# A change to a kernel

A Trainium2 kernel in raw Bass. Each change is traced through the code before it is run; then its result is given, and at the end why.

## The inputs

From the reference program:

~~~python
kernel_name = 'mk_conv_preact_d4_conv_nchw128_r4_88e4a0'
~~~

The reference program's inputs, by name, type and shape:

~~~text
x: float32 [16, 32, 32, 32]
L0_conv_router_w: float32 [128, 8]
L0_conv_w1: float32 [8, 128, 512]
L0_conv_w2: float32 [8, 256, 128]
L1_conv_w_om: float32 [27, 32, 3, 3]
L1_conv_b_om: float32 [27]
L1_conv_w: float32 [32, 32, 3, 3]
L1_conv_b: float32 [32]
L1_conv_gamma: float32 [32]
L1_conv_beta: float32 [32]
L1_conv_bn_mean: float32 [32]
L1_conv_bn_var: float32 [32]
L2_conv_W_enc: float32 [32, 256]
L2_conv_b_enc: float32 [256]
L2_conv_log_dt: float32 [256]
L2_conv_A_log_real: float32 [256, 4]
L2_conv_A_imag: float32 [256, 4]
L2_conv_C_real: float32 [256, 4]
L2_conv_C_imag: float32 [256, 4]
L2_conv_D: float32 [256]
L2_conv_W_glu: float32 [256, 512]
L2_conv_b_glu: float32 [512]
L2_conv_ln_gamma: float32 [256]
L2_conv_ln_beta: float32 [256]
L2_conv_W_dec: float32 [256, 32]
L2_conv_b_dec: float32 [32]
L3_conv_dw_w: float32 [32, 1, 7, 7]
L3_conv_dw_b: float32 [32]
L3_conv_ln_g: float32 [32]
L3_conv_ln_b: float32 [32]
L3_conv_w1: float32 [128, 32]
L3_conv_b1: float32 [128]
L3_conv_w2: float32 [32, 128]
L3_conv_b2: float32 [32]
L3_conv_ls: float32 [32]
~~~

## The kernel

This version passes the check below. Parts that the changes do not touch are left out, as marked.

~~~python
from contextlib import ExitStack
import numpy as np
import concourse.bass as bass
from concourse import mybir
B, C, H, W = 16, 32, 32, 32
P = 128
GI = P // C
NS = B // GI
HW = H * W
HALF = 512
EPS = 1e-5
PT = 2
NE = 8
HID = 256
TOK = (H // PT) * (W // PT)
D0 = C * PT * PT
KK = 9
OMC = 3 * GI * KK
PW = W + 2
TQ = 9
TROWS = TQ * P
TPARTS = (TQ + 1) // 2
TRING = 2
PADLEN = 1200
NT = HW // P
NJ = HALF // P
GRING = 4
DM = 256
NB2 = DM // P
NST = 4
LM = 16
JJ = 4
UL = LM + HW + 4
K7 = 7
DRING = HALF // P
ALL = tuple(range(GI))
PASSES = ((0, (0,)), (0, (1,)), (0, (2, 3)), (1, ALL), (2, ALL), (3, ALL))
SPLIT = 3
def last_pass(s):
    return s + SPLIT - 1
def sums(s):
    bunches = ((0,), (1,), (2, 3)) if s == 0 else ((0, 1), (2, 3))
    return [(images, n) for images in bunches for n in range(2)]
def summed(s, m):
    return sum(len(sums(i)) for i in range(s)) + m
def tiles(s):
    return [(g, n * NJ + j, m) for m, (images, n) in enumerate(sums(s)) for j in range(NJ) for g in images]
TILES = [tiles(s) for s in range(NS)]
def last_tile(s, m):
    return max(t for t, tile in enumerate(TILES[s]) if tile[2] == m)
def place_in(s, m, g):
    images = sums(s)[m][0]
    return images.index(g) if len(images) > 1 else m % 2
def used(a, u):
    return sum(len(units(i)) // PAIR * (PAIR - 1) for i in range(a)) + u // PAIR * (PAIR - 1) + u % PAIR + 1
def part(a, h):
    return a * 2 + h if a < SPLIT else SPLIT + a
GROUPS = ((ALL,), (ALL,), (ALL,), ((0, 1), (2, 3)))
TAIL = 1
CUT = 16
FOLDED = NS - 1
FROWS = H // 2 + 6
def group_of(s):
    return min(s, FOLDED)
def halves(s):
    return range(2) if s < FOLDED else range(1)
def images_of(s):
    return ALL if s < FOLDED else GROUPS[FOLDED][s - FOLDED]
def nth(s, n):
    return 2 * min(s, FOLDED) + max(s - FOLDED, 0) + n
PE_TAPS = (3, 3, 11, 0, 21)
FROM = 1
PW3 = W + K7 - 1
F32 = mybir.dt.float32
I32 = mybir.dt.int32
U32 = mybir.dt.uint32
ALU = mybir.AluOpType
ACT = mybir.ActivationFunctionType
AX = mybir.AxisListType
def columns(fields):
    at, out = 0, {}
    for name, n in fields:
        out[name] = (at, at + n)
        at += n
    return out, at
PARAMS, NPARAM = columns([
    ("l1_b", 1), ("l1_gamma", 1), ("l1_beta", 1), ("l1_mean", 1), ("l1_var", 1), ("b_dec", 1),
    ("dw_b", 1), ("ln3_g", 1), ("ln3_b", 1), ("b2", 1), ("ls", 1), ("dw", K7 * K7), ("b1", 1),
    ("b_enc", NB2), ("log_dt", NB2), ("a_real", NB2 * NST), ("a_imag", NB2 * NST),
    ("c_real", NB2 * NST), ("c_imag", NB2 * NST), ("d", NB2), ("b_glu", 2 * NB2),
    ("ln2_g", NB2), ("ln2_b", NB2), ("w_enc_t", NB2 * C), ("b_om", OMC), ("router", NE),
])
CONSTS, NCONST = columns([
    ("ident", P), ("image_row", GI * KK), ("mean32", P), ("mean256", C),
    ("rank", NE),
])
WEIGHTS, NWEIGHT = columns([
    ("w_om", KK * OMC), ("w_dcn", 3 * C), ("w_glu", NB2 * 2 * DM), ("w_dec", NB2 * C),
    ("w1_3", GI * P), ("w2_3", C),
])
def tiles_of(t):
    return range(2 * t, min(2 * t + 2, TQ))
def tiles_in(slot, t=TPARTS):
    return sum(len(tiles_of(i)) for i in range(slot, t, TRING))
class Banks:
    def __init__(self, full, free, plan):
        self.full, self.free = full, free
        self.where, count = {}, {}
        for name, bank in plan:
            self.where[name] = (bank, count.get(bank, 0))
            count[bank] = count.get(bank, 0) + 1
    def bank(self, *name):
        return self.where[name][0]
    def vacant(self, eng, *name):
        b, k = self.where[name]
        eng.wait_ge(self.free[b], FROM + k)
    def filled(self, eng, *name):
        b, k = self.where[name]
        eng.wait_ge(self.full[b], FROM + k + 1)
    def read(self, eng, *name):
        b, k = self.where[name]
        eng.wait_ge(self.free[b], FROM + k + 1)
class Chain:
    def __init__(self, eng, sem):
        self.eng, self.sem, self.n = eng, sem, 0
    def did(self, op):
        op.then_inc(self.sem, 1)
        self.n += 1
        return self.n
    def wait(self, n=None):
        self.eng.wait_ge(self.sem, self.n if n is None else n)
    def then(self, op):
        self.did(op)
        self.wait()
    def restart(self):
        self.wait()
        self.eng.sem_clear(self.sem)
        self.n = 0
def bunches(a):
    images = PASSES[a][1]
    return [images[i:i + 2] for i in range(0, len(images), 2)]
def units(a):
    return [(images, e, h) for images in bunches(a) for e in range(NE) for h in range(2)]
PAIR = NE * 2
def shares_done(a, i):
    return sum(len(units(k)) // 2 for k in range(a)) + i
def closes(s):
    return [(images, n) for images in GROUPS[s] for n in range(2)]
def parts_of(s):
    return [(n, g) for images, n in closes(s) for g in images]
def unit(s, c):
    return parts_of(s)[c]
def slot(s, c):
    return c % GI
def close_of(s, c):
    n, g = unit(s, c)
    return [q for q, (images, m) in enumerate(closes(s)) if m == n and g in images][0]
def closing(s, q):
    return [c for c in range(2 * GI) if close_of(s, c) == q]
def closed(s, q):
    return sum(len(closes(i)) for i in range(s)) + q
def heads_done(s, i):
    return sum(len(GROUPS[k]) for k in range(s)) + i
class Turns:
    def __init__(self):
        self.at = {}
    def next(self, banks):
        k = self.at.get(banks, 0)
        self.at[banks] = k + 1
        return banks[k % len(banks)]
def bank_plan():
    plan, turns = [], Turns()
    for step in range(-1, NS + 1):
        alone = step <= 0
        small, head = ((0, 1, 5, 6, 7), (0, 1, 2, 5, 6, 7)) if alone else ((0, 1), (0, 1, 2))
        third = (5, 6, 7) if step < NS - 1 else (5, 6, 7, 0, 1, 2)
        def use(banks, *names):
            plan.extend((name, turns.next(banks)) for name in names)
        for kind, *k in order(step):
            if kind == "l0_route":
                use((2,), ("router", k[0]))
            elif kind == "l0_gates":
                use(small, ("turned", k[0]))
            elif kind == "l0_unit":
                a, u = k
                if u < len(units(a)):
                    use(small, ("gate", a, u), ("value", a, u))
                if u and (u - 1) % PAIR == 0:
                    use((2,), ("out", a, (u - 1) // PAIR))
            elif kind == "s4d":
                use(head, *(("turned_k", i) for i in range(3)))
            elif kind == "decoder":
                use(head, ("colmean",), ("constant",))
            elif kind == "l1_conv":
                use(head, *(("omc", k[0], n) for n in k[1]))
            elif kind == "l1_om":
                use(head, *(("om", k[0], n) for n in k[1]))
            elif kind == "l1_table":
                use(head, ("table", *k))
            elif kind == "turn":
                use((3,), ("sampled", *k))
            elif kind == "dcn":
                use((3,), ("dcn", *k))
            elif kind == "l2_y":
                use(third, ("y", *k))
            elif kind == "l2_g":
                use(third, ("gb", *k), ("ga", *k))
            elif kind == "l2_z":
                use(third, ("z", *k))
            elif kind == "l2_close":
                use(third, *((x, *k) for x in ("mu", "sq", "dec")))
            elif kind == "l3_head" and PE_TAPS[k[0]]:
                use(third, *(("tap", k[0], n) for n in halves(k[0])))
            elif kind == "l3_sum":
                use(third, *(("mu3", k[0], n) for n in halves(k[0])))
            elif kind == "l3_center":
                use(third, *(("sq3", k[0], n) for n in halves(k[0])))
            elif kind == "l3_mlp":
                use(third, *(("hid", *k, g) for g in range(GI)), ("mlp", *k))
    return plan
def units_a(a):
    return [("l0_gates", a), ("l0_gated", a)] + [("l0_unit", a, u) for u in range(len(units(a)) + 1)]
def head_a(a):
    parts = [("l1_norm", a)]
    if a < SPLIT:
        parts += [("l1_conv", a, (0,)), ("l1_table", a, 0), ("l1_table", a, 1), ("l1_om", a, (0,)), ("l1_index", a, (0,))]
        parts += [("l1_table", a, t) for t in range(2, TPARTS)]
        parts += [("l1_share", a, (0,)), ("l1_conv", a, (1,)), ("l1_om", a, (1,)), ("l1_index", a, (1,))]
        return parts + [("l1_share", a, (1,))]
    parts += [("l1_conv", a, (0, 1)), ("l1_table", a, 0), ("l1_om", a, (0, 1)), ("l1_table", a, 1)]
    parts += [("l1_index", a, (0, 1)), ("l1_table", a, 2), ("l1_share", a, (0, 1))]
    return parts + [("l1_table", a, t) for t in range(3, TPARTS)]
def order_b(s):
    parts = []
    for t in range(NT * GI + 1):
        if t:
            parts.append((t, "turn", s, t - 1))
            m = TILES[s][t - 1][2]
            if t - 1 == last_tile(s, m):
                parts.append((t, "dcn", s, m))
        if t < NT * GI:
            parts.append((t, "sample", s, t))
    return parts
def order_l2(s, lo, hi):
    cs = [c for q in range(2 * lo, 2 * hi) for c in closing(s, q)]
    parts, due = [("l2_y", s, cs[0], d) for d in range(NB2)], []
    for i, c in enumerate(cs):
        for d in range(NB2):
            if i + 1 < len(cs):
                parts.append(("l2_y", s, cs[i + 1], d))
            parts.append(("l2_g", s, c, d))
        parts += due
        parts += [("l2_z", s, c, d) for d in range(NB2)]
        q = close_of(s, c)
        due = [(kind, s, q) for kind in ("l2_close", "l2_var", "l2_end")] if c == closing(s, q)[-1] else []
    return parts, due
def order_l3(s):
    parts = [("l3_head", s)]
    mine = K7 * K7 - PE_TAPS[s]
    done = 0
    for t in range(mine):
        parts.append(("tap", s, t))
        while done < (t + 1) * PE_TAPS[s] // mine:
            parts.append(("pe_tap", s, mine + done))
            done += 1
    parts += [("l3_sum", s), ("l3_center", s), ("l3_scale", s)]
    return parts + [(kind, s, n) for n in halves(s) for kind in ("l3_mlp", "l3_add")]
WEIGHT = dict(l2_y=3.5, l2_g=3.5, l2_z=1, l2_close=3, l0_unit=2.6, tap=1.4, pe_tap=1, l3_sum=4, l3_center=4, l3_scale=3,
              l3_mlp=6, l1_conv=8)
def spread(parts, places):
    out, parts = [], list(parts)
    for lo, hi, n in places:
        some, parts = parts[:n], parts[n:]
        total, at = sum(WEIGHT.get(x[0], 1) for x in some), 0
        for x in some:
            w = WEIGHT.get(x[0], 1)
            out.append((lo + (at + w / 2) * (hi - lo) / total, *x))
            at += w
    assert not parts
    return out
def heads(s):
    return [("l0_head", s), ("l0_spread", s), ("l0_route", s)]
def order(step):
    last = NS - 1
    if step < 0:
        parts = heads(0) + units_a(0) + [("load_conv",), ("l0_collect", 0), ("l0_tail", 0)] + head_a(0)
        parts.insert(parts.index(("l1_share", 0, (0,))), ("s4d",))
        return parts
    if step == NS:
        parts, due = order_l2(last, TAIL, len(GROUPS[last]))
        rest, close = order_l2(last, 0, TAIL)
        third = order_l3(FOLDED)
        beside = spread(parts[2:], [(0, 10, len(parts) - 2)])
        beside += spread(third, [(0.1, 0.3, 1), (0.4, 7, K7 * K7), (7.4, 10, len(third) - 1 - K7 * K7)])
        beside = [x[1:] for x in sorted(beside, key=lambda x: x[0])]
        return [("l2_head", last, 1)] + rest[CUT:] + parts[:2] + close + beside + due + order_l3(FOLDED + 1)
    parts = [(t, *x) for t, *x in order_b(step)]
    def put(more, *places):
        nonlocal parts
        parts += spread(more, places if len(places) > 1 else [(*places[0], len(more))])
    if step == 0:
        put(units_a(1), (0, 2.5))
        put([("l0_collect", 1)], (2.5, 2.6))
        put([("l0_tail", 1)] + head_a(1), (3.2, 5.5))
        put(units_a(2), (5.6, 11.0))
        put([("l0_collect", 2)], (11.0, 11.1))
        put([("l0_tail", 2)] + head_a(2), (11.9, 15.0))
        put([("decoder",)], (15.1, 15.2))
        put(heads(1), (15.3, 16.3))
        put(units_a(3), (16.3, 22.5))
    if step in (1, 2):
        a = last_pass(step + 1)
        put(units_a(a), (0, 3, 4), (3, 16, 7), (16, 22.5, len(units_a(a)) - 11))
    if step < last:
        a = last_pass(step + 1)
        put([("l0_collect", a)], (22.6, 22.7))
        put([("l0_tail", a)] + head_a(a), (23.9, 24.2, 2), (24.8, 29, len(head_a(a)) - 1))
    if step < last - 1:
        put(heads(step + 2), (29.1, 29.2, 1), (29.2, 29.3, 1), (30.5, 30.6, 1))
    def layer3(s, lo, hi):
        put(order_l3(s), (lo, lo + .5, 1), (lo + .5, hi - 2.5, K7 * K7), (hi - 2, hi + .8, 7))
    if step in (1, 2):
        put([("l2_head", step - 1, 0)], (0, 1))
        put(sum(order_l2(step - 1, 0, 1), []), (3, 16))
        layer3(step - 1, 16, 31)
    if step == last:
        put([("l2_head", last - 1, 0)], (0, 1))
        put(sum(order_l2(last - 1, 0, 1), []), (1.2, 14))
        layer3(last - 1, 14, 22.2)
        put([("l2_head", last, 0)], (16.9, 17))
        put(order_l2(last, 0, TAIL)[0][:CUT], (23.1, 31.9))
    return [x[1:] for x in sorted(parts, key=lambda x: x[0])]
def build(nc, x, w1, w2, w_enc, params, consts, weights, places, out):
    x_v = x.rearrange("(s b) c h w -> (b c) s (h w)", s=NS)
    out_v = out.rearrange("(s b) c h w -> (b c) s (h w)", s=NS)
    table = nc.dram_tensor("corner_table", (2 * GI * TROWS, 2 * C), F32, kind="Internal").ap()
    corners = table
    gates = nc.dram_tensor("gate_of_token", (8 * NE, P), F32, kind="Internal").ap()
    with ExitStack() as ctx:
        def sb(name, shape, dt=F32):
            return ctx.enter_context(nc.sbuf_tensor(name, shape, dt))
        def sem(name):
            return ctx.enter_context(nc.semaphore(name))
        psum = [ctx.enter_context(nc.psum_tensor(f"bank{b}", [P, HALF], F32)) for b in range(8)]
        full = [sem(f"bank{b}_full") for b in range(8)]
        free = [sem(f"bank{b}_free") for b in range(8)]
        B0 = B1 = B2 = Banks(full, free, bank_plan())
        par = sb("par", [P, NPARAM])
        cst = sb("cst", [P, NCONST])
        wts = sb("wts", [P, NWEIGHT])
        w1_sb = sb("w1_sb", [P, NE, 4, P])
        w2_sb = sb("w2_sb", [P, NE, 2, P])
        wenc = sb("wenc", [P, DM])
        def prm(name):
            a, b = PARAMS[name]
            return par[:, a:b]
        def con(name):
            a, b = CONSTS[name]
            return cst[:, a:b]
        def wt(name):
            a, b = WEIGHTS[name]
            return wts[:, a:b]
        ident = con("ident")
        w_om = wt("w_om").rearrange("p (k m) -> p k m", k=KK)
        w_dcn = wt("w_dcn").rearrange("p (b m) -> p b m", b=3)
        w_glu = wt("w_glu").rearrange("p (k m) -> p k m", k=NB2)
        w1_3 = wt("w1_3").rearrange("p (g m) -> p g m", g=GI)
        X = sb("X", [P, NS, HW])
        bst = sb("bst", [P, 4, 2, 6])
        mv = sb("mv", [P, 4, 2])
        std = sb("std", [P, 4])
        rs = sb("rs", [P, 4])
        epst = sb("epst", [P, 1])
        b2ls = sb("b2ls", [P, 1])
        rb = sb("rb", [P, GI, NB2, HALF])
        sqb = sb("sqb", [P, GI, NB2, HALF])
        xp = sb("xp", [P, GI, TOK])
        xpf = xp[:, :, :].rearrange("p g n -> p (g n)")
        lg = sb("lg", [P, 8, NE])
        m1 = sb("m1", [P, 8])
        oh = sb("oh", [P, 8, NE])
        oh2 = sb("oh2", [P, 8, NE])
        gate = sb("gate", [P, 8, NE])
        he = sb("he", [P, 2, HALF])
        xg = sb("xg", [P, 2, HALF])
        xn0 = xg[:, :, :].rearrange("p i n -> p (i n)")
        patches = xn0[:, :].rearrange("p (a b n) -> p a b n", a=PT, b=PT)
        xpad = sb("xpad", [P, PADLEN])
        bb = sb("bb", [P, NT, OMC])
        NK = GI * KK
        NXY = 2 * NK
        cw = [sb(f"cw{i}", [P, NT, NK, 4]) for i in range(2)]
        oms = [t[:, :, :, :].rearrange("p t k a -> p (t k a)")[:, 0:NT * OMC].rearrange("p (t m) -> p t m", t=NT)
               for t in cw]
        def om(a):
            return oms[1 if a < SPLIT else PASSES[a][0] % 2]
        def turned(a):
            return cw[1 if a < SPLIT else PASSES[a][0] % 2][0:8 * NE, :, :, :]\
                .rearrange("p t k a -> p (t k a)")[:, 0:P]
        def share(a, i):
            buf = sqb[:, 0] if a <= SPLIT else tb[:, :, :, :, :].rearrange("p r i g e -> p r (i g e)")
            return buf[:, i % 2]
        fl = sb("fl", [P, NT, 2 * NK])
        fi = fl[:, :, :].bitcast(I32)
        fr = sb("fr", [P, NT, 2 * NK])
        mk, mk1 = (xg[:, i, 0:NT * NK].rearrange("p (t k) -> p t k", t=NT) for i in range(2))
        idx = [sb(f"idx{i}", [P, NT, NK], U32) for i in range(2)]
        rowoff = sb("rowoff", [P, 1])
        tb = sb("tb", [P, TRING, 2, GI, 2 * C])
        gt = sb("gt", [P, GRING, KK, 4, C])
        sm = sb("sm", [P, 2, 3 * P])
        st = sb("st", [P, 2, 3, HALF])
        flat = rb[:, :, :, :].rearrange("p g d n -> p (g d n)")
        cells = TQ * 2 * C
        first = [flat[:, images[0] * cells:(images[-1] + 1) * cells].rearrange("p (t g e) -> p t g e", t=TQ, g=len(images))
                 for s, images in PASSES[:SPLIT]]
        omt = he[:, :, :].rearrange("p i n -> p (i n)")
        oT = [t[:, :, :].rearrange("p t k -> p (t k)")[:, 0:HALF] for t in (fl, fr)]
        sc1 = sb("sc1", [P, 1])
        bi1 = sb("bi1", [P, 1])
        u4 = sb("u4", [P, GI, UL])
        wk = sb("wk", [P, JJ, NB2, P])
        corr = sb("corr", [LM, NB2, P])
        yg = sb("yg", [P, 2, NB2, HALF])
        tg = sb("tg", [P, 2, HALF])
        ae = sb("ae", [P, 2, HALF])
        xn2s = (sqb[:, GI - 1].rearrange("p d n -> p (d n)"), xn0)
        def xn2(s):
            return xn2s[1 if s == NS - 1 else 0]
        musq = sb("musq", [P, HALF])
        var2 = sb("var2", [P, HALF])
        hb_glu = sb("hb_glu", [P, 2 * NB2])
        wdp = sb("wdp", [P, NB2, C])
        wg2 = tg[:, 0, 0:NB2 * C].rearrange("p (d c) -> p d c", d=NB2)
        dconst = sb("dconst", [P, 1])
        dt_t = sb("dt_t", [P, NB2])
        gflat = gt[:, :, :, :, :].rearrange("p g k a c -> p (g k a c)")
        nv = NB2 * NST * LM
        vr = gflat[:, 0:nv].rearrange("p (d n l) -> p d n l", d=NB2, n=NST)
        vi = gflat[:, nv:2 * nv].rearrange("p (d n l) -> p d n l", d=NB2, n=NST)
        kw = gflat[:, 2 * nv:2 * nv + NB2 * LM * C].rearrange("p (d l s) -> p d l s", d=NB2, l=LM)
        at = 2 * nv + NB2 * LM * C
        v1, v2 = (gflat[:, at + i * nv // 2:at + (i + 1) * nv // 2]
                  .rearrange("p (d n l) -> p d n l", d=NB2, n=NST) for i in range(2))
        at += nv
        kr, cum, cor = (gflat[:, at + a * NB2 * LM:at + b * NB2 * LM].rearrange("p (i d l) -> p i d l", d=NB2, l=LM)
                        for a, b in ((0, 4), (4, 6), (6, 7)))
        cor = cor[:, 0]
        at += 7 * NB2 * LM
        s4 = {}
        for n in ("ea ar am ra zr zi hr hi t1 t2 t3 t4 wr wi er ei cr ci").split():
            s4[n] = gflat[:, at:at + NB2 * NST].rearrange("p (d n) -> p d n", d=NB2)
            at += NB2 * NST
        cb15 = sb("cb15", [P, NB2])
        xp3 = sb("xp3", [P, PW3 * PW3])
        rbf = rb[:, :, :, :].rearrange("p g d n -> p (g d n)")
        sqf = sqb[:, :, :, :].rearrange("p g d n -> p (g d n)")
        ya = rbf[:, 0:2 * HW].rearrange("p (i n) -> p i n", i=2)
        yc, ysq = sqf[:, 0:HW], sqf[:, HW:2 * HW]
        hg = yg[:, :, :, :].rearrange("p a d n -> p (a d) n")
        t3 = (musq, var2)
        diag = musq[:, :].rearrange("p (i m) -> p i m", i=DRING)
        w1f = w1_sb[:, :, :, :].rearrange("p e b m -> p (e b m)")
        w2f = w2_sb[:, :, :, :].rearrange("p e b m -> p (e b m)")
        ya_f = w1f[:, 0:2 * HALF].rearrange("p (i n) -> p i n", i=2)
        yc_f, ysq_f = w1f[:, 2 * HALF:3 * HALF], w1f[:, 3 * HALF:4 * HALF]
        x_f = [w1f[:, (4 + i) * HALF:(5 + i) * HALF] for i in range(2)]
        xp3_f = w1f[:, 6 * HALF:6 * HALF + FROWS * PW3]
        hg_f = w2f[:, 0:GI * HALF].rearrange("p (g n) -> p g n", g=GI)
        diag_f = xpf[:, 0:DRING * P].rearrange("p (i m) -> p i m", i=DRING)
        def ya_(s):
            return ya if s < FOLDED else ya_f
        def yc_(s, n):
            return yc[:, n * HALF:(n + 1) * HALF] if s < FOLDED else yc_f
        def ysq_(s, n):
            return ysq[:, n * HALF:(n + 1) * HALF] if s < FOLDED else ysq_f
        def hg_(s):
            return hg if s < FOLDED else hg_f
        def t3_(s, n):
            return t3[n][:, :] if s < FOLDED else ya_f[:, 1]
        def diag_(s):
            return diag if s < FOLDED else diag_f
        xpad_v = xpad[:, 0:PW * PW].rearrange("p (y x) -> p y x", y=PW)
        xp3_v = xp3[:, :].rearrange("p (y x) -> p y x", y=PW3)
        xp3_fv = xp3_f.rearrange("p (y x) -> p y x", y=FROWS)
        def window(s, t, n=None):
            if s >= FOLDED:
                return xp3_fv[:, t // K7:t // K7 + H // 2, t % K7:t % K7 + W]
            y0, rows_ = (0, H) if n is None else (n * (H // 2), H // 2)
            return xp3_v[:, y0 + t // K7:y0 + t // K7 + rows_, t % K7:t % K7 + W]
        names = """x0_in x_in par_in wts_in w_in0 w_in1 table_zero zeros_set exp_done a_inv eps_set s1_std
            s4_done wg_done k_there dec_there
            var_ready0 var_ready1 var_ready2 var_ready3 std_ready0 std_ready1 std_ready2 std_ready3
            xn0_ready xp_in o_in max_ready exp_ready gate_ready gate_out patch_ready he_used
            xpad_ready om_ready mask_ready idx_ready smp_ready relu_done
            u_ready glu_done sq_ready ln2_ready rstd2_ready x2_added
            xp3_ready y3_ready diag_ready diag_used ysq_ready rstd3_ready yz_ready yn_ready x3_ready fold_in x_fold_in out_done
            dve_chain act_chain pool_chain held""".split()
        S = {n: sem(n) for n in names}
        first_out = sem("first_out")
        share_in = [sem(f"share_in{i}") for i in range(2)]
        table_out = [sem(f"table_out{t}") for t in range(TRING)]
        u_in = [sem(f"u_in{g}") for g in range(GI)]
        gathered = [sem(f"gathered{i}") for i in range(GRING)]
        block = ctx.enter_context(nc.Block())
        def rows(images):
            return slice(images[0] * C, (images[-1] + 1) * C)
        def span(a, halves):
            images = PASSES[a][1]
            return halves[0], slice(halves[0] * NJ, (halves[-1] + 1) * NJ), slice(images[0] * KK, (images[-1] + 1) * KK)
        def summed_up(eng, s, n):
            if PE_TAPS[s]:
                B2.read(eng, "tap", s, n)
            else:
                eng.wait_ge(S["y3_ready"], sum(len(halves(i)) for i in range(s) if not PE_TAPS[i]) + n + 1)
        def tokens(buf, images):
            return buf[:, images[0] * TOK:(images[-1] + 1) * TOK]
        def spread_share(eng, a, i):
            images, e, h = units(a)[2 * i]
            n = len(images) * TOK // P
            some = bass.AP(gates.tensor, (images[0] * (TOK // P) * NE + e) * P, [[0, P], [NE * P, n], [1, P]])
            eng.dma_start(share(a, i)[:, 0:n * P].rearrange("p (t n) -> p t n", t=n), some).then_inc(share_in[i % 2], 16)
        def spread_patches(eng, s, images):
            for dy in range(PT):
                eng.wait_ge(S["xn0_ready"], s * PT + dy + 1)
                for dx in range(PT):
                    for g in images:
                        at = (dy * PT + dx) * C
                        eng.dma_start(xp[at:at + C, g], patches[g * C:(g + 1) * C, dy, dx]).then_inc(S["xp_in"], 16)
        def collect_patches(eng, a, images):
            for i in range(len(bunches(a))):
                B0.read(eng, "out", a, i)
            for g in images:
                i = [i for i, bunch in enumerate(bunches(a)) if g in bunch][0]
                k = (g - bunches(a)[i][0]) * TOK
                for dy in range(PT):
                    for dx in range(PT):
                        at = (dy * PT + dx) * C
                        eng.dma_start(patches[g * C:(g + 1) * C, dy, dx], oT[i][at:at + C, k:k + TOK])\
                           .then_inc(S["o_in"], 16)
        def run(eng, parts, end=None):
            for step in range(-1, NS + 1):
                for name, *args in order(step):
                    if name in parts:
                        parts[name](*args)
                if end:
                    end()
        @block.sync
        def _(sp):
            sp.dma_start(X[:, 0], x_v[:, 0]).then_inc(S["x0_in"], 16)
            sp.dma_start(par[:, :], params).then_inc(S["par_in"], 16)
            sp.dma_start(cst[:, :], consts).then_inc(S["par_in"], 16)
            for started in u_in + table_out:
                sp.sem_inc(started, FROM)
            tables = table.rearrange("(h g q p) e -> h q p g e", h=2, g=GI, p=P)
            def loads():
                sp.dma_start(wts[:, :], weights).then_inc(S["wts_in"], 16)
                sp.dma_start(bb[:, :, :].rearrange("p t m -> p (t m)"), places).then_inc(S["wts_in"], 16)
                sp.dma_start(wenc[:, :], w_enc).then_inc(S["wts_in"], 16)
                sp.dma_start(X[:, 1:NS], x_v[:, 1:NS]).then_inc(S["x_in"], 16)
                sp.wait_ge(S["zeros_set"], 1)
                for t in range(TQ):
                    sp.dma_start(tables[1, t], tb[:, 0, 0]).then_inc(S["table_zero"], 16)
                    sp.dma_start(tables[0, t][:, 1:GI], tb[:, 0, 0, 1:GI]).then_inc(S["table_zero"], 16)
            def l0_spread(s):
                if s:
                    B0.filled(sp, "out", last_pass(s - 1), len(bunches(last_pass(s - 1))) - 1)
                spread_patches(sp, s, ALL if s else ALL[0::2])
                if s == 0:
                    loads()
            def l0_gates(a):
                B0.read(sp, "turned", a)
                if a:
                    for loaded in share_in:
                        sp.wait_ge(loaded, 16 * shares_done(a, 0) // 2)
                sp.dma_start(gates, turned(a)).then_inc(S["gate_out"], 16)
                if a > SPLIT:
                    for i in range(TRING):
                        sp.wait_ge(table_out[i], FROM + 16 * PASSES[a - 1][0] * tiles_in(i))
                sp.wait_ge(S["gate_out"], 16 * (a + 1))
                if a:
                    sp.wait_ge(S["patch_ready"], shares_done(a, 0))
                for i in range(2):
                    spread_share(sp, a, i)
            def l0_unit(a, u):
                if u == len(units(a)) or u % 2:
                    return
                if u // 2 + 2 < len(units(a)) // 2:
                    sp.wait_ge(S["patch_ready"], shares_done(a, u // 2 + 1))
                    spread_share(sp, a, u // 2 + 2)
            def l0_collect(a):
                collect_patches(sp, a, PASSES[a][1])
            def l1_table(a, t):
                s, images = PASSES[a]
                if a < SPLIT:
                    B0.read(sp, "table", a, t)
                    if a and t == 0:
                        sp.wait_ge(S["table_zero"], 16 * 2 * TQ)
                    for q in tiles_of(t):
                        sp.dma_start(tables[0, q][:, images[0]:images[-1] + 1], first[a][:, q]).then_inc(first_out, 16)
# ... lines 601 to 604 left out
                for q in tiles_of(t):
                    sp.dma_start(tables[s % 2, q], tb[:, t % TRING, q % 2]).then_inc(table_out[t % TRING], 16)
            def l2_head(s, i):
                sp.wait_ge(S["u_ready"], heads_done(s, i) + 1)
                if s and i == 0:
                    B2.filled(sp, "z", s - 1, 2 * GI - 1, NB2 - 1)
                for g in GROUPS[s][i]:
                    for j in range(JJ):
                        sp.dma_start(u4[j * C:(j + 1) * C, g, LM + j:LM + j + HW],
                                     xn2(s)[g * C:(g + 1) * C, :]).then_inc(u_in[g], 16)
            def l3_head(s):
                if s < FOLDED:
                    return
                r = rows(images_of(s))
# ... lines 619 to 622 left out
                for n in range(2):
                    sp.dma_start(x_f[s - FOLDED][n * 2 * C:(n + 1) * 2 * C], X[r, FOLDED, n * HALF:(n + 1) * HALF])\
                      .then_inc(S["x_fold_in"], 16)
            def l3_add(s, n):
                sp.wait_ge(S["x3_ready"], nth(s, n) + 1)
                if s >= FOLDED:
                    for half in range(2):
                        sp.dma_start(out_v[rows(images_of(s)), FOLDED, half * HALF:(half + 1) * HALF],
                                     x_f[s - FOLDED][half * 2 * C:(half + 1) * 2 * C]).then_inc(S["out_done"], 16)
                    return
                sp.dma_start(out_v[:, s, n * HALF:(n + 1) * HALF],
                             X[:, s, n * HALF:(n + 1) * HALF]).then_inc(S["out_done"], 16)
            run(sp, dict(l0_spread=l0_spread, l0_gates=l0_gates, l0_unit=l0_unit, l0_collect=l0_collect, l1_table=l1_table, l2_head=l2_head, l3_head=l3_head, l3_add=l3_add))
            sp.wait_ge(S["out_done"], 16 * 2 * (NS + 1))
        @block.gpsimd
        def _(pool):
# ... lines 639 to 643 left out
            pool.memset(rowoff[:, :], 0.0)
            pool.memset(tb[:, :, :, :, :], 0.0).then_inc(S["zeros_set"], 1)
            def mul(o, a, b):
                ch.did(pool.tensor_tensor(o, a, b, ALU.mult))
            def add(o, a, b, op=ALU.add):
                ch.did(pool.tensor_tensor(o, a, b, op))
            def cmul(ore, oim, ar, ai, br, bi, ta, tb_):
                mul(ta[0], ar, br)
                mul(ta[1], ai, bi)
                mul(tb_[0], ar, bi)
                mul(tb_[1], ai, br)
                ch.wait()
                add(ore, ta[0], ta[1], ALU.subtract)
                add(oim, tb_[0], tb_[1])
                ch.wait()
            q = {n: t[:, :, :] for n, t in s4.items()}
            ta, tb_ = (q["t1"], q["t2"]), (q["t3"], q["t4"])
            pool.wait_ge(S["a_inv"], 1)
            pool.wait_ge(S["par_in"], 32)
# ... lines 663 to 768 left out
        def _(act):
# ... lines 770 to 796 left out
            def root(layer, n, images=ALL):
                r = rows(images)
                act.wait_ge(S[f"var_ready{layer}"], n)
                act.activation(std[r, layer:layer + 1], mv[r, layer, 1:2], ACT.Sqrt, bias=epst[r, :])\
                   .then_inc(S[f"std_ready{layer}"], 1)
            def l0_route(s):
                act.wait_ge(S["max_ready"], s + 1)
                act.activation(lg[:, :, :], lg[:, :, :], ACT.Exp).then_inc(S["exp_ready"], 1)
            def l0_result(a, i):
                B0.filled(act, "out", a, i)
                w = len(bunches(a)[i]) * TOK
                act.activation(oT[i][:, 0:w], psum[2][:, 0:w], ACT.Copy).then_inc(free[2], 1)
# ... lines 809 to 823 left out
            def l0_spread(s):
                if s == 0:
                    spread_patches(act, s, ALL[1::2])
            def l0_collect(a):
                l0_result(a, len(bunches(a)) - 1)
            def l1_conv(a, halves):
                for n in halves:
                    b = B0.bank("omc", a, n)
                    B0.filled(act, "omc", a, n)
                    act.activation(omt[0:OMC, n * HALF:(n + 1) * HALF], psum[b][0:OMC, :], ACT.Copy)\
                       .then_inc(free[b], 1)
            def l1_table(a, t):
# ... lines 836 to 846 left out
                act.wait_ge(table_out[t % TRING], FROM + 16 * ((s - 1) * tiles_in(t % TRING) + tiles_in(t % TRING, t)))
                to = tb[:, t % TRING, 0:n].rearrange("p i g (a c) -> p a (i g) c", a=2)
                act.activation(to, got.rearrange("p a i g c -> p a (i g) c"), ACT.Copy).then_inc(free[b], 1)
            def l1_index(a, halves):
                h, ts_, ks = span(a, halves)
                act.wait_ge(S["om_ready"], part(a, h) + 1)
                act.activation(mk[:, ts_, ks], om(a)[:, ts_, 2 * NK + ks.start:2 * NK + ks.stop], ACT.Tanh, scale=0.5)\
                   .then_inc(S["mask_ready"], 1)
# ... lines 855 to 863 left out
            def dcn(s, m):
                r = rows(sums(s)[m][0])
                b = B1.bank("dcn", s, m)
                B1.filled(act, "dcn", s, m)
                act.activation(psum[b][r, :], psum[b][r, :], ACT.Relu, bias=bi1[r, :], scale=sc1[r, :])\
                   .then_inc(S["relu_done"], 1)
            def l2_y(s, c, d):
                b = B2.bank("y", s, c, d)
                B2.filled(act, "y", s, c, d)
                if c >= 2:
                    B2.filled(act, "ga", s, c - 2, NB2 - 1)
                act.activation(yg[:, c % 2, d], psum[b][:, :], ACT.Gelu_apprx_tanh,
                               bias=cb15[:, d:d + 1]).then_inc(free[b], 1)
# ... lines 877 to 887 left out
            def l2_z(s, c, d):
                B2.read(act, "z", s, c, d)
                if c >= GI:
                    B2.filled(act, "sq", s, close_of(s, c - GI))
                elif s:
                    B2.filled(act, "mlp", s - 1, 1)
                act.activation(sqb[:, slot(s, c), d], rb[:, slot(s, c), d], ACT.Square).then_inc(S["sq_ready"], 1)
            def l2_close(s, q):
                images, n = closes(s)[q]
                r = rows(images)
                b = B2.bank("mu", s, q)
                B2.filled(act, "mu", s, q)
                act.wait_ge(S["x2_added"], FROM + closed(s, q))
                act.activation(musq[r, :], psum[b][r, :], ACT.Square).then_inc(free[b], 1)
            def l2_end(s, q):
                images, n = closes(s)[q]
                r = rows(images)
                B2.read(act, "sq", s, q)
                act.activation(var2[r, :], var2[r, :], ACT.Ln, bias=epst[r, :]).then_inc(S["ln2_ready"], 1)
                act.wait_ge(S["ln2_ready"], closed(s, q) + 1)
                act.activation(var2[r, :], var2[r, :], ACT.Exp, scale=-0.5).then_inc(S["rstd2_ready"], 1)
            def pe_tap(s, t):
                i = t - (K7 * K7 - PE_TAPS[s])
                if i == 0 and s < FOLDED:
                    act.wait_ge(S["x2_added"], FROM + closed(s + 1, 0))
                if i >= DRING:
                    act.wait_ge(S["diag_used"], FROM + sum(max(k - 1, 0) for k in PE_TAPS[:s]) + i - DRING + 1)
                act.activation(diag_(s)[:, i % DRING], ident, ACT.Copy, scale=prm("dw")[:, t:t + 1])\
                   .then_inc(S["diag_ready"], 1)
# ... lines 917 to 927 left out
            def l3_scale(s):
                for n in halves(s):
                    act.wait_ge(S["yz_ready"], nth(s, n) + 1)
                    act.activation(yc_(s, n), yc_(s, n), ACT.Identity, scale=prm("ln3_g"), bias=prm("ln3_b"))\
                       .then_inc(S["yn_ready"], 1)
            def l3_mlp(s, n):
                for g in range(GI):
                    B2.filled(act, "hid", s, n, g)
                    if n and g == 0:
                        B2.filled(act, "mlp", s, 0)
                    b = B2.bank("hid", s, n, g)
                    act.activation(hg_(s)[:, g], psum[b][:, :], ACT.Gelu_apprx_tanh, bias=prm("b1"))\
                       .then_inc(free[b], 1)
            def l3_add(s, n):
                b = B2.bank("mlp", s, n)
                B2.filled(act, "mlp", s, n)
                act.activation(t3_(s, n), psum[b][:, :], ACT.Identity, bias=b2ls[:, :], scale=prm("ls"))\
                   .then_inc(free[b], 1)
            run(act, dict(s4d=s4d, l0_head=lambda s: root(0, s + 1), l0_spread=l0_spread, l0_route=l0_route,
                          l0_unit=l0_unit, l0_collect=l0_collect, l1_norm=lambda a: root(1, a + 1, PASSES[a][1]), l1_conv=l1_conv, l1_table=l1_table,
                          l1_index=l1_index, turn=turn, dcn=dcn, l2_head=lambda s, i: root(2, heads_done(s, i) + 1, GROUPS[s][i]), l2_y=l2_y, l2_g=l2_g, l2_z=l2_z,
                          l2_close=l2_close, l2_end=l2_end, l3_head=lambda s: root(3, s + 1, images_of(s)), pe_tap=pe_tap,
                          l3_center=l3_center, l3_scale=l3_scale, l3_mlp=l3_mlp, l3_add=l3_add))
        @block.vector
        def _(dve):
# ... lines 953 to 991 left out
            def load_conv():
                dve.wait_ge(S["wts_in"], 48)
                dve.wait_ge(S["x_in"], 16)
                ch.did(tt(bb[:, :, :], bb[:, :, :], prm("b_om").unsqueeze(1).to_broadcast([P, NT, OMC]), ALU.add))
# ... lines 996 to 1005 left out
            def l0_head(s):
                mean, r = norm(s, 0, s + 1)
                grid = X[:, s].rearrange("p (h a w b) -> p a b h w", h=H // PT, a=PT, b=PT)
                for dy in range(PT):
                    ts(patches[:, dy].rearrange("p b (h w) -> p b h w", h=H // PT), grid[:, dy], mean, r,
                       ALU.subtract, ALU.mult).then_inc(S["xn0_ready"], 1)
# ... lines 1012 to 1015 left out
                def over(v):
                    return v[:, :].unsqueeze(2).to_broadcast([P, 8, NE])
# ... lines 1018 to 1020 left out
                def first_max(o, src):
                    ch.then(dve.tensor_reduce(m1[:, :], src, AX.X, ALU.max))
                    ch.then(tt(o, src, over(m1), ALU.is_equal))
                    ch.then(tt(o, o, rank, ALU.mult))
                    ch.then(dve.tensor_reduce(m1[:, :], o, AX.X, ALU.max))
                    ch.then(tt(o, o, over(m1), ALU.is_equal))
# ... lines 1027 to 1040 left out
            def l0_gates(a):
                b = B0.bank("turned", a)
                B0.filled(dve, "turned", a)
                ts(turned(a), psum[b][0:8 * NE, 0:P], 1.0, None, ALU.mult).then_inc(free[b], 1)
            def l0_gated(a):
                l0_share(a, 0)
            def l0_share(a, i):
                images = units(a)[2 * i][0]
                w = len(images) * TOK
                dve.wait_ge(share_in[i % 2], 16 * (shares_done(a, 0) // 2 + i // 2 + 1))
                tt(xg[:, i % 2, 0:w], tokens(xpf, images), share(a, i)[:, 0:w], ALU.mult).then_inc(S["patch_ready"], 1)
# ... lines 1052 to 1071 left out
            def l1_norm(a):
                s, images = PASSES[a]
                r = rows(images)
                mean, rstd = norm(s, 1, a + 1, images)
                ts(xpad_v[r, 1:H + 1, 1:W + 1], X[r, s].rearrange("p (h w) -> p h w", w=W), mean, rstd,
                   ALU.subtract, ALU.mult).then_inc(S["xpad_ready"], 1)
# ... lines 1078 to 1144 left out
            def dcn(s, m):
                images, n = sums(s)[m]
                r = rows(images)
                dve.wait_ge(S["relu_done"], summed(s, m) + 1)
                xh = X[r, s, n * HALF:(n + 1) * HALF]
                b = B1.bank("dcn", s, m)
                tt(xh, xh, psum[b][r, :], ALU.add).then_inc(free[b], 1)
            def l2_head(s, i):
                r = rows(GROUPS[s][i])
                images = GROUPS[s][i]
                n = max(m for m, (some, half) in enumerate(sums(s)) if some[-1] <= images[-1])
                B1.read(dve, "dcn", s, n)
                mean, rstd = norm(s, 2, heads_done(s, i) + 1, images)
# ... lines 1158 to 1161 left out
            def l2_g(s, c, d):
                B2.read(dve, "ga", s, c, d)
                stt(out=tg[:, d], in0=tg[:, d], scalar=1.0, in1=ae[:, d], op0=ALU.add, op1=ALU.mult)\
                    .then_inc(S["glu_done"], 1)
# ... lines 1166 to 1176 left out
            def l2_var(s, q):
                r = rows(closes(s)[q][0])
                b = B2.bank("sq", s, q)
                B2.filled(dve, "sq", s, q)
                B2.read(dve, "mu", s, q)
                tt(var2[r, :], psum[b][r, :], musq[r, :], ALU.subtract).then_inc(free[b], 1)
# ... lines 1183 to 1193 left out
            def l3_head(s):
                r, at = rows(images_of(s)), group_of(s)
                dve.wait_ge(S["x2_added"], FROM + (closed(s + 1, 0) if s < FOLDED else closed(at, 2 * (s - FOLDED + 1))))
                mean, rstd = norm(at, 3, s + 1, images_of(s))
                pd = K7 // 2
                ts(xp3_v[r, pd:pd + H, pd:pd + W], X[r, at].rearrange("p (h w) -> p h w", w=W), mean, rstd,
                   ALU.subtract, ALU.mult).then_inc(S["xp3_ready"], 1)
                if s < FOLDED:
                    dve.wait_ge(S["xp3_ready"], s + 1)
                else:
                    dve.wait_ge(S["fold_in"], 16 * 2 * (s - FOLDED + 1))
            last = [0, 0]
            def tap(s, t):
                win = window(s, t)
                weight = prm("dw")[:, t:t + 1]
# ... lines 1209 to 1214 left out
                else:
                    ch.wait(last[a])
                    op = stt(out=y, in0=win, scalar=weight, in1=y, op0=ALU.mult, op1=ALU.add)
                last[a] = ch.did(op)
            def l3_sum(s):
                y = ya_(s)
                ch.wait()
# ... lines 1222 to 1227 left out
                for n in halves(s):
                    h = slice(n * HALF, (n + 1) * HALF)
                    B2.filled(dve, "tap", s, n)
                    b = B2.bank("tap", s, n)
                    tt(y[:, 0, h], y[:, 0, h], psum[b][:, :], ALU.add).then_inc(free[b], 1)
            def l3_center(s):
                for n in halves(s):
                    h = slice(n * HALF, (n + 1) * HALF)
                    B2.filled(dve, "mu3", s, n)
                    summed_up(dve, s, n)
                    b = B2.bank("mu3", s, n)
                    tt(yc_(s, n), ya_(s)[:, 0, h], psum[b][:, :], ALU.subtract).then_inc(free[b], 1)
            def l3_scale(s):
                for n in halves(s):
                    dve.wait_ge(S["rstd3_ready"], nth(s, n) + 1)
                    B2.read(dve, "mu3", s, n)
                    tt(yc_(s, n), yc_(s, n), ysq_(s, n), ALU.mult).then_inc(S["yz_ready"], 1)
            def l3_add(s, n):
                B2.read(dve, "mlp", s, n)
                if s < FOLDED:
                    xh = X[:, s, n * HALF:(n + 1) * HALF]
                else:
                    xh = x_f[s - FOLDED]
                    dve.wait_ge(S["x_fold_in"], 16 * 2 * (s - FOLDED + 1))
                tt(xh, xh, t3_(s, n), ALU.add).then_inc(S["x3_ready"], 1)
            run(dve, dict(load_conv=load_conv, decoder=decoder, l0_head=l0_head, l0_route=l0_route,
                          l0_gates=l0_gates, l0_gated=l0_gated, l0_unit=l0_unit, l0_tail=l0_tail, l1_norm=l1_norm, l1_om=l1_om, l1_index=l1_index, l1_share=l1_share,
                          sample=sample, dcn=dcn, l2_head=l2_head, l2_g=l2_g, l2_z=l2_z, l2_var=l2_var,
                          l2_end=l2_end, l3_head=l3_head, tap=tap, l3_sum=l3_sum, l3_center=l3_center,
                          l3_scale=l3_scale, l3_add=l3_add), end=ch.restart)
        @block.tensor
        def _(pe):
# ... lines 1260 to 1263 left out
            def load_conv():
                pe.wait_ge(S["wts_in"], 48)
# ... lines 1266 to 1297 left out
            def l0_route(s):
                pe.wait_ge(S["xp_in"], (s + 1) * GI * PT * PT * 16)
                B0.vacant(pe, "router", s)
                for t in range(8):
                    op = mm(psum[2][:, t * NE:(t + 1) * NE], xp[:, t // 2, t % 2 * P:(t % 2 + 1) * P],
                            prm("router"), start=True, stop=True)
                op.then_inc(full[2], 1)
            def l0_gates(a):
                b = B0.bank("turned", a)
                pe.wait_ge(S["gate_ready"], PASSES[a][0] + 1)
                B0.vacant(pe, "turned", a)
                pe.transpose(psum[b][0:8 * NE, 0:P], gate[:, :, :].rearrange("p t e -> p (t e)"), ident)\
                  .then_inc(full[b], 1)
# ... lines 1311 to 1322 left out
            def l0_out(a, u):
                images, e, h = units(a)[u]
                w = len(images) * TOK
                B0.read(pe, "value", a, u)
                first, last = u % PAIR == 0, u % PAIR == PAIR - 1
                if first:
                    B0.vacant(pe, "out", a, u // PAIR)
                mm(psum[2][:, 0:w], w2_sb[:, e, h], he[:, u % 2, 0:w], start=first, stop=last)\
                    .then_inc(full[2] if last else S["he_used"], 1)
            def l1_table(a, t):
                pe.wait_ge(S["xpad_ready"], a + 1)
# ... lines 1334 to 1360 left out
            def turn(s, t):
                pe.wait_ge(S["smp_ready"], FROM + s * NT * GI + t + 1)
                B1.vacant(pe, "sampled", s, t)
                for k in range(3):
                    op = pe.transpose(psum[3][:, k * P:(k + 1) * P], sm[:, t % 2, k * P:(k + 1) * P], ident)
                op.then_inc(full[3], 1)
# ... lines 1367 to 1400 left out
            def l2_z(s, c, d):
                n, g = unit(s, c)
                b = B2.bank("z", s, c, d)
                B2.vacant(pe, "z", s, c, d)
                r, at = slice(d * C, (d + 1) * C), LM + d + n * HALF
                mm(psum[b][:, :], wenc[r, d * P:(d + 1) * P], u4[r, g, at:at + HALF], start=True, stop=True)\
                    .then_inc(full[b], 1)
# ... lines 1408 to 1421 left out
            def pe_tap(s, t):
                many = PE_TAPS[s]
                i = t - (K7 * K7 - many)
                if i == 0:
                    if s < FOLDED:
                        pe.wait_ge(S["xp3_ready"], s + 1)
                    else:
                        pe.wait_ge(S["fold_in"], 16 * 2 * (s - FOLDED + 1))
                    for n in halves(s):
                        B2.vacant(pe, "tap", s, n)
                pe.wait_ge(S["diag_ready"], sum(PE_TAPS[:s]) + i + 1)
                for n in halves(s):
                    op = mm(psum[B2.bank("tap", s, n)][:, :], diag_(s)[:, i % DRING], window(s, t, n),
                            start=i == 0, stop=i == many - 1)
                    if i == many - 1:
                        op.then_inc(full[B2.bank("tap", s, n)], 1)
                if i < many - 1:
                    op.then_inc(S["diag_used"], 1)
            def l3_sum(s):
                for n in halves(s):
                    summed_up(pe, s, n)
                    b = B2.bank("mu3", s, n)
                    B2.vacant(pe, "mu3", s, n)
                    mm(psum[b][:, :], con("mean32"), ya_(s)[:, 0, n * HALF:(n + 1) * HALF], start=True, stop=True)\
                        .then_inc(full[b], 1)
            def l3_center(s):
                for n in halves(s):
                    pe.wait_ge(S["ysq_ready"], nth(s, n) + 1)
                    b = B2.bank("sq3", s, n)
                    B2.vacant(pe, "sq3", s, n)
                    mm(psum[b][:, :], con("mean32"), ysq_(s, n), start=True, stop=True).then_inc(full[b], 1)
# ... lines 1453 to 1466 left out
            def l0_unit(a, u):
                if u < len(units(a)):
                    l0_h(a, u)
                if u:
                    l0_out(a, u - 1)
            run(pe, dict(load_conv=load_conv, s4d=s4d, decoder=decoder, l0_route=l0_route,
                         l0_gates=l0_gates, l0_unit=l0_unit, l1_conv=l1_conv, l1_om=l1_om, l1_table=l1_table, turn=turn, dcn=dcn,
                         l2_y=l2_y, l2_g=l2_g, l2_z=l2_z, l2_close=l2_close, pe_tap=pe_tap, l3_sum=l3_sum,
                         l3_center=l3_center, l3_mlp=l3_mlp))
def shape_constants():
    c = np.zeros((P, NCONST), np.float32)
    def put(name, a):
        lo, hi = CONSTS[name]
        c[:, lo:hi] = a.reshape(P, hi - lo)
# ... lines 1481 to 1486 left out
def tap_places():
    base = np.zeros((P, NT, 3, GI, KK), np.float32)
    p, t, k = np.arange(P)[:, None, None], np.arange(NT)[None, :, None], np.arange(KK)[None, None, :]
    base[:, :, 0] = (t * (P // W) + p // W + k // 3)[:, :, None]
    base[:, :, 1] = (p % W + k % 3 + 0 * t)[:, :, None]
    return base.reshape(P, NT * OMC)
def lay_out(a):
    f = {n: np.asarray(v) for n, v in a.items()}
    L0, L1, L2, L3 = (f"L{i}_conv_" for i in range(4))
    def patch(w, axis):
        w = np.moveaxis(w, axis, 0)
        w = w.reshape((C, PT, PT) + w.shape[1:])
        w = np.moveaxis(w, 0, 2)
        return np.moveaxis(w.reshape((D0,) + w.shape[3:]), 0, axis)
# ... lines 1501 to 1503 left out
    def put(name, v):
        lo, hi = PARAMS[name]
        params[:, lo:hi] = v.reshape(P, hi - lo)
    def by_image(v):
        return np.concatenate([v.reshape(C, -1)] * GI, axis=0)
    def by_state(v):
        return v.reshape(NB2, P, -1).transpose(1, 0, 2)
# ... lines 1511 to 1521 left out
    put("w_enc_t", f[L2 + "W_enc"].T.reshape(NB2, P, C).transpose(1, 0, 2))
    kinds = [list(range(0, 2 * KK, 2)), list(range(1, 2 * KK, 2)), list(range(2 * KK, 3 * KK))]
    b_om = np.stack([f[L1 + "b_om"][k] for k in kinds])
    put("b_om", np.broadcast_to(b_om[:, None], (3, GI, KK)).reshape(1, OMC).repeat(P, 0))
    put("router", patch(f[L0 + "router_w"], 0))
    weights = np.zeros((P, NWEIGHT), np.float32)
    def put_w(name, v):
        lo, hi = WEIGHTS[name]
        weights[:, lo:hi] = v.reshape(P, hi - lo)
# ... lines 1531 to 1551 left out
def kernel(**inputs):
# ... lines 1553 to 1556 left out
    args = [nc.dram_tensor(name, a.shape, mybir.dt.from_np(a.dtype), kind="ExternalInput").ap()
            for name, a in arrays.items()]
    out = nc.dram_tensor("out", (B, C, H, W), F32, kind="ExternalOutput").ap()
# ... lines 1560 to 1563 left out
~~~

## The check

Each version is built for the chip and then run in the instruction-level simulator with its race detector on. The run must end, and the outputs must be finite and agree with the reference within bounds. A version can fail by a data race, a semaphore race, a deadlock, NaN or inf, wrong values, a read of memory that it has not written, or a refusal by the build. The simulator fills memory that was never written with NaN and refuses most reads of bytes that still belong to an earlier tile. The race detector takes semaphore waits and drains, with what follows from them, as order. Queue order serves between TensorE's matmuls and transposes, except in the row-tile case below; on another engine it does not order a compute instruction's write after an earlier compute instruction's read, whatever the distance. It also counts as data races, when nothing orders them, two engines on one PSUM bank and 32-partition quadrant, reads included; two matmuls from different row tiles of one tiling mode into one bank and quadrant; and two Pool instructions in which different Q7 cores both read or both write the same 16 partitions, the cores being counted from each operand's start partition. A wait on an engine's compute instruction covers its earlier compute instructions. Most reads of SBUF or PSUM bytes last written under another tensor's name are refused, padding included.

## Change 1, to the kernel above

~~~diff
--- before.py
+++ after.py
@@ -57,7 +57,7 @@
     return a * 2 + h if a < SPLIT else SPLIT + a
 GROUPS = ((ALL,), (ALL,), (ALL,), ((0, 1), (2, 3)))
 TAIL = 1
-CUT = 16
+CUT = 20
 FOLDED = NS - 1
 FROWS = H // 2 + 6
 def group_of(s):
@@ -210,7 +210,7 @@
             elif kind == "l2_close":
                 use(third, *((x, *k) for x in ("mu", "sq", "dec")))
             elif kind == "l3_head" and PE_TAPS[k[0]]:
-                use(third, *(("tap", k[0], n) for n in halves(k[0])))
+                use(third if k[0] <= FOLDED else (4,), *(("tap", k[0], n) for n in halves(k[0])))
             elif kind == "l3_sum":
                 use(third, *(("mu3", k[0], n) for n in halves(k[0])))
             elif kind == "l3_center":
@@ -289,11 +289,14 @@
     if step == NS:
         parts, due = order_l2(last, TAIL, len(GROUPS[last]))
         rest, close = order_l2(last, 0, TAIL)
-        third = order_l3(FOLDED)
-        beside = spread(parts[2:], [(0, 10, len(parts) - 2)])
-        beside += spread(third, [(0.1, 0.3, 1), (0.4, 7, K7 * K7), (7.4, 10, len(third) - 1 - K7 * K7)])
+        third, fourth = order_l3(FOLDED), order_l3(FOLDED + 1)
+        taps, (l3_sum, *ends) = third[1:1 + K7 * K7], third[1 + K7 * K7:]
+        beside = spread(parts[2:], [(0, 7.3, len(parts) - 2)]) + spread(third[:1] + taps, [(0.1, 0.3, 1), (0.4, 7.2, K7 * K7)])
         beside = [x[1:] for x in sorted(beside, key=lambda x: x[0])]
-        return [("l2_head", last, 1)] + rest[CUT:] + parts[:2] + close + beside + due + order_l3(FOLDED + 1)
+        fourth = list(enumerate(fourth)) + list(zip((6.5, 18.5, 24.5, 34.5), ends))
+        fourth = [x[1] for x in sorted(fourth, key=lambda x: x[0])]
+        due.insert(1, l3_sum)
+        return [("l2_head", last, 1)] + rest[CUT:] + parts[:2] + close + beside + due + fourth
     parts = [(t, *x) for t, *x in order_b(step)]
     def put(more, *places):
         nonlocal parts
@@ -462,14 +465,15 @@
         diag = musq[:, :].rearrange("p (i m) -> p i m", i=DRING)
         w1f = w1_sb[:, :, :, :].rearrange("p e b m -> p (e b m)")
         w2f = w2_sb[:, :, :, :].rearrange("p e b m -> p (e b m)")
-        ya_f = w1f[:, 0:2 * HALF].rearrange("p (i n) -> p i n", i=2)
+        ya_f = [t.rearrange("p (i n) -> p i n", i=2)
+                for t in (w1f[:, 0:2 * HALF], tb[:, :, :, :, :].rearrange("p r i g e -> p (r i g e)"))]
         yc_f, ysq_f = w1f[:, 2 * HALF:3 * HALF], w1f[:, 3 * HALF:4 * HALF]
         x_f = [w1f[:, (4 + i) * HALF:(5 + i) * HALF] for i in range(2)]
         xp3_f = w1f[:, 6 * HALF:6 * HALF + FROWS * PW3]
         hg_f = w2f[:, 0:GI * HALF].rearrange("p (g n) -> p g n", g=GI)
         diag_f = xpf[:, 0:DRING * P].rearrange("p (i m) -> p i m", i=DRING)
         def ya_(s):
-            return ya if s < FOLDED else ya_f
+            return ya if s < FOLDED else ya_f[s - FOLDED]
         def yc_(s, n):
             return yc[:, n * HALF:(n + 1) * HALF] if s < FOLDED else yc_f
         def ysq_(s, n):
@@ -477,7 +481,7 @@
         def hg_(s):
             return hg if s < FOLDED else hg_f
         def t3_(s, n):
-            return t3[n][:, :] if s < FOLDED else ya_f[:, 1]
+            return t3[n][:, :] if s < FOLDED else ya_f[s - FOLDED][:, 1]
         def diag_(s):
             return diag if s < FOLDED else diag_f
         xpad_v = xpad[:, 0:PW * PW].rearrange("p (y x) -> p y x", y=PW)
~~~

### Trace

1. The hunks in order.
   - `CUT` goes from 16 to 20, moving four items of `order_l2(last, 0, TAIL)` from step 4 to step 3. The moved items use banks 5, 6, 7, 0, 1, 2 and `musq`, `var2`.
   - The `tap` bank for s = 4 becomes bank 4 (`full[4]`, `free[4]`).
   - The step-NS order: `l3_sum` 3 enters `due` at index 1; `l3_center`, `l3_scale`, `l3_mlp`, `l3_add` of s = 3 are placed among the parts of s = 4.
   - `ya_f` becomes a list; entry 1 is a view of `tb`.
   - `ya_` and `t3_` index that list by `s - FOLDED`.

2. `CUT`. For s = 3, `parts_of(3)` starts (0,0), (0,1), (1,0), (1,1), so cs = 0..3. Item counts: 2 y; then 4 and two z (8); 4 and two z (14); y and g for c = 3 and 2 (18); `l2_close`, `l2_var`, `l2_end` of q0 (21); z c2 (23); g c3 (25); z c3 (27). The cut at 20 leaves `l2_end` q0 first of `rest[CUT:]` in step 4. Nothing is lost or repeated, as both sides use the same `CUT`.

3. Does the earlier `l2_close` q0 overwrite `musq` while layer 3 of s = 2 needs it as `t3[0]` or `diag`? That layer ends near 23.0, and the cut items start at 23.1. Act reaches `l2_close` after `l2_z`, where `B2.read(act, "z", ...)` waits on a free that appears to come from DVE's left-out `l2_z`. If so, that instruction follows DVE's `l3_add(2, ...)`, and the wait covers both. `l2_var` writes `var2` only after `B2.filled(dve, "sq", s, q)`, which follows the same Act squares. No fault shows in the printed lines.

4. Bank 4. `use(third if k[0] <= FOLDED else (4,), ...)` gives one use, k = 0, since `halves(4)` is `range(1)`. No printed plan entry names bank 4 otherwise. PE waits `free[4]` >= 1; the last of 21 matmuls raises `full[4]` to 2; DVE waits 2, adds, and raises `free[4]` to 2; `summed_up` waits 2. The starting `FROM` increments of the bank semaphores are left out; `full` and `free` are declared for eight banks, so nothing shows bank 4 being skipped.

5. Lengths of the new order. `order_l3(3)` has 1 head, 49 taps and no PE taps, then five entries; `ends` holds four, matching the four keys. `order_l3(4)` has 1 + 28 + 21 = 50 parts before its `l3_sum`. Keys 6.5, 18.5, 24.5 and 34.5 all fall among its taps.

6. Is there a bank cycle? From z c7 d0 the six-bank ring runs z, z, mu, sq, dec, mu3(3), then sq3(3), hid 0..3, mlp(3). hid 2 reuses the `sq` bank, freed by `l2_var` q3, which DVE does after `l3_sum` 3. That `l3_sum` needs no PE tap because `PE_TAPS[3]` is 0. hid 3 reuses `dec`, whose reader belongs to q3's close, before `l3_head` 4. Act's `pe_tap` waits only on older `diag_used` counts. No cycle appears.

7. `ya_f[1]`. `tb` has 2*2*4*64 = 1024 fp32 per partition, exactly 2 × 512. Its last users are `l1_table` of pass 5 (Act writes, SP reads with `table_out`) and the shares, all by step 2. DVE writes it in step 4, after `sample` of step 3. The gathers behind that step read the tables those DMAs wrote. Their waits are left out, but step 3's data depends on them. The memory is written again under the name `tb`, so the name rule is met. The first-tap lines are left out.

8. Does the earlier `l3_head(4)` overwrite `xp3_f` under the taps of s = 3? DVE runs `l3_sum(3)` first, and its `ch.wait()` closes all 49 taps before `xp3_ready` reaches 5. SP's wait before the fold DMA is in the four left-out lines; a wait for `xp3_ready` would close it, since the source `xp3` rows need one anyway. `fold_in` is also sound on that footing: DVE waits 32 for s = 3 before it raises `xp3_ready` to 5.

9. The same SP function issues `x_f`: `sp.dma_start(x_f[s - FOLDED][...], X[r, FOLDED, ...]).then_inc(S["x_fold_in"], 16)`, two DMAs per s. The only printed wait is in DVE's `l3_add`: `dve.wait_ge(S["x_fold_in"], 16 * 2 * (s - FOLDED + 1))`, 32 for s = 3 and 64 for s = 4.

10. Before the change, SP met `l3_add(3)`, whose `sp.wait_ge(S["x3_ready"], nth(s, n) + 1)` follows DVE's wait for 32, before `l3_head(4)`. The third and fourth increments could not exist when DVE waited for 32.

11. After the change `l3_head(4)` is item 0 of `fourth` and `l3_add(3)` sits at 34.5. SP therefore issues both `x_f[1]` DMAs before it waits on `x3_ready` for s = 3. DVE also passes `l3_head(4)` and many taps before its wait for 32. Four DMAs worth 64 can now feed that wait.

12. Could an earlier event prove the first two landed? DVE's `fold_in` waits count different DMAs. SP queue order is no proof: the Trainium skill's DMA page says completion is not FIFO per issuing engine, and that two DMAs in flight sharing one semaphore can let a wait pass before the earlier has landed. `x3_ready` now comes too late. DVE's `l3_head` is printed whole and has no `x_fold_in` wait. Only left-out lines could hold one, and the old order gave no need for it.

13. The consequence: DVE's `tt(xh, xh, t3_(s, n), ALU.add)` for s = 3 may also touch `x_f[0]` before its DMA ends. The ambiguous wait is the root of that data race.

14. Remaining shared buffers. `yc_f`, `ysq_f` and `hg_f` are reused by s = 4 only after DVE's `l3_add(3)`, whose `B2.read(dve, "mlp", ...)` follows the readers. `t3_` for s = 3 writes `ya_f[0][:, 1]` after `l3_sum` 3 consumed it. `diag_f` in `xpf` was last needed in layer 0.

15. Weighing. Banks, shapes and the `tb` reuse show no fault. `x_fold_in` lost its only printed separation between two batches, on every schedule, because SP's order is fixed. The forecast is a semaphore race at the wait for 32, with the unordered `x_f[0]` access behind it.

Verdict before the run: it fails with a semaphore race (chance of passing: 17 in 100).

### Result

The version passed the check. It also gave the right result on a Trainium2 chip.

## Why change 1 passed

A near version deadlocked:

~~~text
DeadlockException: Deadlock detected!
simulate(): machine quiescent with 17 timeline(s) still parked — deadlock:
  core 0 I-13646: parked on SemWait { wait: SyncWait { sync_type: semaphore, id: 114, ant_name: Some("bank6_free"), wait_mode: sem_ge_imm, wait_value: Some(126), wait_reg: None }, receive_overhead_ns: 12 }
  core 0 I-13711: parked on SemWait { wait: SyncWait { sync_type: semaphore, id: 96, ant_name: Some("barrier_Pool_Activation_PE_DVE_SP_gather"), wait_mode: sem_ge_imm, wait_value: Some(4), wait_reg: None }, receive_overhead_ns: 8 }
[cut]
~~~

From that version to this one:

~~~diff
--- before.py
+++ after.py
@@ -211,5 +211,5 @@
                 use(third, *((x, *k) for x in ("mu", "sq", "dec")))
             elif kind == "l3_head" and PE_TAPS[k[0]]:
-                use(third, *(("tap", k[0], n) for n in halves(k[0])))
+                use(third if k[0] <= FOLDED else (4,), *(("tap", k[0], n) for n in halves(k[0])))
             elif kind == "l3_sum":
                 use(third, *(("mu3", k[0], n) for n in halves(k[0])))
~~~

The easiest place to break was the bank of `("tap", 4, 0)`. The plan books it at `l3_head` of s = 4, now first in `fourth`, but DVE frees it only in `l3_sum` of s = 4. The moved entries of s = 3 lie between.

If that tap drew from `third`, six banks in step NS, the plan would run tap(4), sq3(3), four `hid`, mlp(3). The seventh entry returns to the tap's bank. PE would wait in `B2.vacant` for mlp(3), at key 24.5, with later `pe_tap` items of s = 4 behind it. DVE would free the bank only after `l3_add` of s = 3, which needs mlp(3). That is a cycle.

The near version has this plan and stops on `bank6_free` at 126, which fits this wait of PE: the printed plan puts tap(4) and mlp(3) on bank 6 with 125 entries before mlp(3), and `vacant` waits for `FROM + 125`. The message names neither engine nor pair. `(4,)` breaks the cycle: no other entry of `bank_plan` uses bank 4, and mlp(3) then returns to the bank of mu3(3), freed in `l3_center` of s = 3. The rule, one reader-freed turn per bank entry, comes from the code. Before the change, all of layer 3 for s = 3 preceded `l3_head` of s = 4, so `third` was safe there.

This version also passed on the chip; the near one was not run there.

The trace in hindsight. Steps 12, 13 and 15 went wrong. Step 12 dismissed `fold_in` because it "count[s] different DMAs" and took only the warnings about completion order and a shared semaphore from the Trainium skill's DMA page. The same page makes each engine's semaphore increment a strongly ordered write, landing after that engine's earlier writes across its queues.

SP issues the `x_f[0]` DMAs before the fold DMAs of s = 4, and DVE's printed `l3_head` waits for `fold_in` at 64 before `l3_add` of s = 3. The `x_f` copies span 64 rows, so the page's rule gives 16 engines. If the fold copies also use 16, which their left-out lines would show, 64 implies that `x_f[0]` and its 32 have landed. The run shows no race, but not which order the detector used.

Step 6 counted the ring correctly but never asked what it would be without bank 4; step 4 treated `(4,)` as bookkeeping.

To carry over. When entries are interleaved into a fixed bank rotation, count the bookings between a long-held bank's booking and its release, and ask whether the release needs one of them. Before calling a shared DMA semaphore ambiguous, look for a wait, passed before the doubtful one, for the full count of DMAs issued afterwards on the same queue over the same engines, which the strongly ordered increment makes cover the earlier writes.
